# A change to a kernel

A Trainium2 kernel in raw Bass. Each change is traced through the code before it is run; then its result is given, and at the end why.

## The inputs

The reference program's inputs, by name, type and shape:

~~~text
x: float32 [8192, 64]
adj: float32 [8192, 8192]
L0_gnn_W: float32 [64, 64]
L0_gnn_b: float32 [64]
L0_gnn_scale: float32 []
L0_gnn_Wq: float32 [64, 64]
L0_gnn_bq: float32 [64]
L0_gnn_scale_q: float32 []
L0_gnn_Wk: float32 [64, 64]
L0_gnn_bk: float32 [64]
L0_gnn_scale_k: float32 []
L0_gnn_att_bias: float32 []
L0_gnn_att_scale: float32 []
L1_gnn_W: float32 [128, 64]
L1_gnn_b: float32 [64]
~~~

## The kernel

This version passes the check below. Parts that the changes do not touch are left out, as marked.

~~~python
from contextlib import ExitStack
import concourse.bass as bass
from concourse import mybir
F32 = mybir.dt.float32
F16 = mybir.dt.float16
ALU = mybir.AluOpType
ACT = mybir.ActivationFunctionType
AX = mybir.AxisListType
P = 128
N = 8192
D = 64
NT = N // P
S = 512
NB = N // S
T = S // P
STEPS_A = NB * NB
STEPS_B = NB * (NB + 1) // 2
DSLOTS = 4
LOWER = NB * (NB - 1) // 2
RING = 8
AHEAD = 4
CH = 8
NCH = NT // CH
FULL = 32768.0
EPS = 1e-5
(ES, ESQ, ESK, ATT_BIAS, ATT_SCALE) = range(5)
def two_layers(nc, adj_sq, x_nat, x_t, w_t, wqk_t, w1, b1, scalars, out):
    ctx = ExitStack()
    with ctx:
        def sb(name, shape, dt=F32):
            return ctx.enter_context(nc.sbuf_tensor(name, shape, dt))
        def sem(name):
            return ctx.enter_context(nc.semaphore(name))
        def pb(name, shape, dt=F32):
            return ctx.enter_context(nc.psum_tensor(name, shape, dt))
        kst = sb("k_stack", [P, N], F16)
        q1 = sb("q_stack", [P, N], F16)
        q2 = sb("q_stack_swapped", [P, N], F16)
        h = sb("h", [P, NT, D])
        xn = sb("x_then_x1", [P, NT, D])
        nb_a = sb("neighbour_sum_a", [P, NT, D])
        deg_a = sb("degree_a", [P, NT])
        ident = sb("ident", [P, P])
        ident16 = sb("ident16", [P, P], F16)
        fold = sb("fold", [P, D])
        ones = sb("ones", [P, P])
        zero16 = sb("zero16", [P, S], F16)
        w1_sb = sb("w1_sb", [P, D])
        b1_sb = sb("b1_sb", [1, T * D])
        sc_in = sb("scalars_sb", [P, 5])
# ... lines 51 to 57 left out
        bank = [pb(f"bank{i}", [P, 512]) for i in range(8)]
        sc = bank[0:4]
        acc_sup, acc_nb, acc_deg, misc = bank[4:8]
        names = """loaded ones_ready setup_chain
            lin_h_ready sig_h_ready ratio_h_ready factor_h_ready h_ready h_t_ready h_rows_ready
            lin_qk_ready sig_qk_ready ratio_qk_ready factor_qk_ready qk_ready hi_ready lo_ready
            stack_t_ready stacks_a stacks_v prologue_chain exps_ready
# ... lines 65 to 71 left out
        slot_landed = [sem(f"slot_landed{r}") for r in range(RING)]
# ... lines 73 to 78 left out
        with ExitStack() as pro:
            def tmp(name, shape, dt=F32):
                return pro.enter_context(nc.sbuf_tensor(name, shape, dt))
            xt = tmp("x_t_sb", [D + 1, N])
            w_sb = tmp("w_sb", [D + 1, D])
            wqk_sb = tmp("wqk_sb", [D + 1, 2 * D])
            ht = [tmp(f"h_t{i}", [D + 1, CH * P]) for i in range(2)]
# ... lines 86 to 98 left out
            e2 = tmp("exp_pair", [P, CH, 2])
            c2 = tmp("scale_pair", [P, CH, 2])
            c2s = tmp("signed_scale_pair", [P, CH, 2])
            qk32 = [tmp(f"qk32_{i}", [P, CH, 2, D]) for i in range(2)]
            natq = [tmp(f"nat_q{i}", [P, CH, 3, D], F16) for i in range(2)]
            natk = [tmp(f"nat_k{i}", [P, CH, 2, D], F16) for i in range(2)]
            lin_h = bank[0][:, :].rearrange("p (t d) -> p t d", d=D)
            hT = [bank[1], bank[2]]
            lin_qk = [bank[3][:, :].rearrange("p (t c d) -> p t c d", c=2, d=D),
                      bank[4][:, :].rearrange("p (t c d) -> p t c d", c=2, d=D)]
            stk, st1, st2 = (bank[i][:, :].bitcast(F16) for i in (5, 6, 7))
            def pow_into(pool, out_, base, exponent):
                return pool.tensor_tensor(out_, base, exponent, ALU.pow)
            with nc.Block() as block:
                @block.sync
                def _(sp):
                    for dst, src in ((sc_in[:, :], scalars), (w_sb[:, :], w_t), (wqk_sb[:, :], wqk_t),
                                     (xt[0:D, :], x_t), (xn[:, :, :], x_nat), (w1_sb[:, :], w1),
                                     (b1_sb[:, :], b1)):
                        sp.dma_start(dst, src).then_inc(m["loaded"], 16)
                @block.gpsimd
                def _(pool):
                    chain = m["setup_chain"]
                    pool.memset(xt[D:D + 1, :], 1.0).then_inc(m["ones_ready"], 1)
                    pool.drain()
                    for b in range(2):
                        pool.memset(ht[b][D:D + 1, :], 1.0).then_inc(m["ones_ready"], 1)
                        pool.drain()
                    pool.memset(half[:, :], -0.5).then_inc(m["ones_ready"], 1)
                    pool.memset(phalf[:, :], 0.5).then_inc(m["ones_ready"], 1)
                    pool.memset(minus_one[:, :], -1.0).then_inc(m["ones_ready"], 1)
                    pool.memset(one4[:, :], 1.0).then_inc(m["ones_ready"], 1)
                    pool.memset(zero4[:, :], 0.0).then_inc(m["ones_ready"], 1)
                    pool.memset(ident[:, :], 0.0).then_inc(chain, 1)
                    pool.wait_ge(chain, 1)
                    pool.affine_select(out=ident[:, :], in_=ident[:, :], compare_op=ALU.not_equal, fill=1.0,
                                       base=0, pattern=[[-1, P]], channel_multiplier=1).then_inc(chain, 1)
                    pool.wait_ge(chain, 2)
                    pool.tensor_copy(ident16[:, :], ident[:, :]).then_inc(m["ones_ready"], 1)
                    pool.memset(ones[:, :], 1.0).then_inc(m["ones_ready"], 1)
                    pool.memset(zero16[:, :], 0.0).then_inc(m["ones_ready"], 1)
                    pool.memset(fold[:, :], 0.0).then_inc(chain, 1)
                    pool.wait_ge(chain, 3)
                    pool.affine_select(out=fold[:, :], in_=fold[:, :], compare_op=ALU.not_equal, fill=1.0,
                                       base=0, pattern=[[-1, D]], channel_multiplier=1).then_inc(chain, 1)
                    pool.wait_ge(chain, 4)
                    pool.affine_select(out=fold[:, :], in_=fold[:, :], compare_op=ALU.not_equal, fill=1.0,
                                       base=-D, pattern=[[-1, D]], channel_multiplier=1)\
                        .then_inc(m["ones_ready"], 1)
                    pool.memset(nb_a[:, 0:T, :], 0.0).then_inc(m["nb_a_zero"], 1)
                    pool.memset(deg_a[:, 0:T], 0.0).then_inc(m["nb_a_zero"], 1)
                    for n in range(NCH + 1):
                        if n < NCH:
                            pool.wait_ge(m["ratio_h_ready"], n + 1)
                            if n >= 1:
                                pool.wait_ge(m["h_ready"], n)
                            pow_into(pool, fh[:, :], vh[:, :], phalf[:, 0:CH]).then_inc(m["factor_h_ready"], 1)
                        if n >= 1:
                            pool.wait_ge(m["ratio_qk_ready"], n)
                            if n >= 2:
                                pool.wait_ge(m["qk_ready"], n - 1)
                            pow_into(pool, fqk[:, :, :], vqk[:, :, :],
                                     phalf[:, 0:2 * CH].rearrange("p (t c) -> p t c", c=2))\
                                .then_inc(m["factor_qk_ready"], 1)
                @block.tensor
                def _(pe):
                    pe.wait_ge(m["loaded"], 16 * 7)
                    pe.wait_ge(m["ones_ready"], 12)
                    for n in range(NCH + 3):
                        if n < NCH:
                            if n >= 1:
                                pe.wait_ge(m["h_ready"], n)
                            for t in range(CH):
                                c = (n * CH + t) * P
                                mm = pe.matmul(lin_h[:, t, :], xt[:, c:c + P], w_sb[:, :], start=True, stop=True)
                            mm.then_inc(m["lin_h_ready"], 1)
                        if 1 <= n <= NCH:
                            k = n - 1
                            pe.wait_ge(m["h_ready"], k + 1)
                            if k >= 1:
                                pe.wait_ge(m["h_rows_ready"], k)
                            for t in range(CH):
                                mm = pe.transpose(hT[t // 4][0:D, (t % 4) * P:(t % 4 + 1) * P],
                                                  h[:, k * CH + t, :], ident[:, :])
                            mm.then_inc(m["h_t_ready"], 1)
                        if n >= 3:
                            k = n - 3
                            pe.wait_ge(m["hi_ready"], k + 1)
                            pe.wait_ge(m["lo_ready"], k + 1)
                            if k >= 1:
                                pe.wait_ge(m["stacks_a"], k)
                                pe.wait_ge(m["stacks_v"], k)
                            for t in range(CH):
                                o = slice(t * P, (t + 1) * P)
                                pe.transpose(stk[:, o], natk[k % 2][:, t, :, :].rearrange("p c d -> p (c d)"),
                                             ident16[:, :])
                                pe.transpose(st1[:, o], natq[k % 2][:, t, 0:2, :].rearrange("p c d -> p (c d)"),
                                             ident16[:, :])
                                mm = pe.transpose(st2[:, o], natq[k % 2][:, t, 1:3, :]
                                                  .rearrange("p c d -> p (c d)"), ident16[:, :])
                            mm.then_inc(m["stack_t_ready"], 1)
                        if 1 <= n <= NCH:
                            k = n - 1
                            pe.wait_ge(m["h_rows_ready"], k + 1)
                            if k >= 1:
                                pe.wait_ge(m["qk_ready"], k)
                            for t in range(CH):
                                mm = pe.matmul(bank[3 + t // 4][:, (t % 4) * P:(t % 4 + 1) * P],
                                               ht[k % 2][:, t * P:(t + 1) * P], wqk_sb[:, :],
                                               start=True, stop=True)
                            mm.then_inc(m["lin_qk_ready"], 1)
                @block.scalar
                def _(act):
                    act.wait_ge(m["loaded"], 16 * 7)
                    act.activation(ex[:, 0:3], sc_in[:, ES:ESK + 1], ACT.Exp).then_inc(m["exps_ready"], 1)
                    for n in range(NCH + 3):
                        if n < NCH:
                            act.wait_ge(m["lin_h_ready"], n + 1)
                            if n >= 1:
                                act.wait_ge(m["ratio_h_ready"], n)
                            act.activation(sigh[:, :], lin_h[:, :, 0], ACT.Sigmoid)
                            act.activation(sqh[:, :, :], lin_h, ACT.Square).then_inc(m["sig_h_ready"], 1)
                        if 1 <= n <= NCH:
                            k = n - 1
                            act.wait_ge(m["h_t_ready"], k + 1)
                            if k >= 2:
                                act.wait_ge(m["lin_qk_ready"], k - 1)
                            for b in range(2):
                                mm = act.activation(ht[k % 2][0:D, b * 512:(b + 1) * 512], hT[b][0:D, :], ACT.Copy)
                            mm.then_inc(m["h_rows_ready"], 1)
                        if 2 <= n < NCH + 2:
                            k = n - 2
                            act.wait_ge(m["qk_ready"], k + 1)
                            if k >= 2:
                                act.wait_ge(m["stack_t_ready"], k - 1)
                            act.activation(natq[k % 2][:, :, 0, :], qk32[k % 2][:, :, 0, :], ACT.Copy)
                            act.activation(natk[k % 2][:, :, 0, :], qk32[k % 2][:, :, 1, :], ACT.Copy)
                            act.activation(natq[k % 2][:, :, 2, :], qk32[k % 2][:, :, 0, :], ACT.Copy)\
                                .then_inc(m["hi_ready"], 1)
                        if 1 <= n <= NCH:
                            k = n - 1
                            act.wait_ge(m["lin_qk_ready"], k + 1)
                            if k >= 1:
                                act.wait_ge(m["ratio_qk_ready"], k)
                            for b in range(2):
                                act.activation(sigqk[:, 4 * b:4 * b + 4, :], lin_qk[b][:, :, :, 0], ACT.Sigmoid)
                                mm = act.activation(sqqk[:, CH * b:CH * b + CH, :], bank[3 + b][:, :]
                                                    .rearrange("p (t d) -> p t d", d=D), ACT.Square)
                            mm.then_inc(m["sig_qk_ready"], 1)
                        if n >= 3:
                            k = n - 3
                            act.wait_ge(m["stack_t_ready"], k + 1)
                            o = slice(k * CH * P, (k + 1) * CH * P)
                            act.activation(kst[:, o], stk, ACT.Copy)
                            act.activation(q1[:, o], st1, ACT.Copy).then_inc(m["stacks_a"], 1)
                @block.vector
                def _(dve):
                    chain = m["prologue_chain"]
                    done = [0]
                    def then(ins):
                        ins.then_inc(chain, 1)
                        done[0] += 1
                        dve.wait_ge(chain, done[0])
# ... lines 262 to 275 left out
                    for n in range(NCH + 3):
                        if n < NCH:
# ... lines 278 to 285 left out
                            dve.scalar_tensor_tensor(out=vh[:, :], in0=vh[:, :], scalar=-1.0, in1=uh[:, :],
                                                     op0=ALU.add, op1=ALU.mult).then_inc(m["ratio_h_ready"], 1)
                        if 2 <= n < NCH + 2:
                            k = n - 2
                            dve.wait_ge(m["factor_qk_ready"], k + 1)
                            if k >= 2:
                                dve.wait_ge(m["hi_ready"], k - 1)
                            then(dve.tensor_tensor(gqk[:, :, :], fqk[:, :, :], c2[:, :, :], ALU.mult))
                            for b in range(2):
                                dve.tensor_tensor(qk32[k % 2][:, 4 * b:4 * b + 4, :, 1:D], lin_qk[b][:, :, :, 1:D],
                                                  gqk[:, 4 * b:4 * b + 4, :].unsqueeze(3)
                                                  .to_broadcast([P, 4, 2, D - 1]), ALU.mult)
                            dve.tensor_tensor(qk32[k % 2][:, :, :, 0], tqk[:, :, :], c2s[:, :, :], ALU.mult)\
                                .then_inc(m["qk_ready"], 1)
                        if n >= 3:
                            k = n - 3
                            dve.wait_ge(m["stack_t_ready"], k + 1)
                            dve.tensor_copy(q2[:, k * CH * P:(k + 1) * CH * P], st2).then_inc(m["stacks_v"], 1)
                        if n < NCH:
                            dve.wait_ge(m["factor_h_ready"], n + 1)
                            dve.tensor_tensor(h[:, n * CH:(n + 1) * CH, 1:D], lin_h[:, :, 1:D],
                                              fh[:, :].unsqueeze(2).to_broadcast([P, CH, D - 1]), ALU.mult)
                            dve.tensor_copy(h[:, n * CH:(n + 1) * CH, 0], th[:, :]).then_inc(m["h_ready"], 1)
                        if 2 <= n < NCH + 2:
                            k = n - 2
                            dve.wait_ge(m["hi_ready"], k + 1)
                            dve.tensor_tensor(natq[k % 2][:, :, 1, :], qk32[k % 2][:, :, 0, :],
                                              natq[k % 2][:, :, 0, :], ALU.subtract)
                            dve.tensor_tensor(natk[k % 2][:, :, 1, :], qk32[k % 2][:, :, 1, :],
                                              natk[k % 2][:, :, 0, :], ALU.subtract).then_inc(m["lo_ready"], 1)
                        if 1 <= n <= NCH:
                            k = n - 1
                            dve.wait_ge(m["sig_qk_ready"], k + 1)
                            if k >= 1:
                                dve.wait_ge(m["factor_qk_ready"], k)
                            v3 = "p (t c) -> p t c"
                            then(dve.tensor_tensor(tqk[:, :, :], sigqk[:, :, :], e2[:, :, :], ALU.mult))
                            then(dve.tensor_scalar(tqk[:, :, :], tqk[:, :, :], 1.1, None, ALU.add))
                            then(dve.tensor_reduce(uqk[:, :, :].rearrange("p t c -> p (t c)"),
# ... lines 325 to 328 left out
                            dve.scalar_tensor_tensor(out=vqk[:, :, :], in0=vqk[:, :, :], scalar=-1.0,
                                                     in1=uqk[:, :, :], op0=ALU.add, op1=ALU.mult)\
                                .then_inc(m["ratio_qk_ready"], 1)
        ring = sb("adjacency_ring", [P, RING, T, S])
        prod = [sb(f"product{u}", [P, 2, S]) for u in range(2)]
        hs = sb("h_of_step", [P, T, D])
        xs = sb("x1_of_step", [P, T, D])
# ... lines 336 to 355 left out
        def square(idx):
            return adj_sq[bass.ds(idx, 1), :, :].rearrange("s p f -> (s p) f")
        def slot(r):
            return ring[:, r, :, :].rearrange("p t i -> p (t i)")
        def at_reg(i, n):
            return slice(i, i + n) if isinstance(i, int) else bass.ds(i, n)
        def tile_of(sl, t):
            return ring[:, bass.ds(sl, 1), t, :].rearrange("p a i -> p (a i)")
        def value(eng):
            return lambda v: v if isinstance(v, int) else eng.snap(v)
        def upper_count(eng, I):
            return eng.snap(I * (NB - 1) & (NB - 1))
        def squares_before(I):
            return I * (I - 1) >> 1
        def row_of(eng, c, second):
            snap = value(eng)
            if not second:
                return snap(c), snap(c * (NB + 1)), snap(c * (2 * NB - 1) + NB & (2 * NB - 1))
            return snap(c * (NB - 1) + (NB - 1) & (NB - 1)), snap(c * NB + NB), snap(c + 1)
        def pairs_of(eng, count):
            return value(eng)(count + 1 >> 1)
        @block.sync
        def _(sp):
            def relay(k_slot, landed):
                sp.wait_ge(slot_landed[k_slot], landed)
                sp.sem_inc(m["adj_landed"], 1)
            for r in range(RING):
                sp.dma_start(slot(r), adj_sq[r]).then_inc(slot_landed[r], 16)
            for r in range(AHEAD):
                relay(r, 16)
            with sp.Fori(1, STEPS_A // RING) as g:
                for r in range(RING):
                    s = sp.snap(g * RING + r)
                    I = sp.snap((s >> 4) & (NB - 1))
                    at = sp.snap(I * NB + ((s + I) & (NB - 1)), min_val=0, max_val=NB * NB - 1)
                    landed = sp.snap((g + (r + AHEAD) // RING) * 16)
                    used = sp.snap((g - 1) * RING + (r + 3))
                    relay((r + AHEAD) % RING, landed)
                    sp.wait_ge(chunk_used[1], used)
                    sp.dma_start(slot(r), square(at)).then_inc(slot_landed[r], 16)
            sq = sp.alloc_register("square")
            wrap = sp.alloc_register("wrap")
            nxt = sp.alloc_register("next_row")
            late = sp.alloc_register("late")
            sp.reg_mov(sq, 0)
            def issue_b(r, at):
                sp.dma_start(slot(r), square(at)).then_inc(slot_landed[r], 16)
                sp.reg_alu(sq, sq, 1, ALU.add)
                sp.reg_alu(wrap, sq, NB - 1, ALU.bitwise_and)
                sp.reg_alu(wrap, wrap, NB - 1, ALU.add)
                sp.reg_alu(wrap, wrap, 4, ALU.logical_shift_right)
                sp.reg_alu(wrap, wrap, 1, ALU.bitwise_xor)
                sp.reg_alu(nxt, sq, 4, ALU.logical_shift_right)
                sp.reg_alu(late, nxt, NB // 2 - 1, ALU.add)
                sp.reg_alu(late, late, 4, ALU.logical_shift_right)
                sp.reg_alu(late, late, NB, ALU.add)
                sp.reg_alu(nxt, late, nxt, ALU.subtract)
                sp.reg_alu(nxt, nxt, NB + 1, ALU.mult)
                sp.reg_alu(nxt, nxt, sq, ALU.subtract)
                sp.reg_alu(nxt, nxt, wrap, ALU.mult)
                sp.reg_alu(sq, sq, nxt, ALU.add)
            ga = STEPS_A // RING
            for r in range(RING):
                relay((r + AHEAD) % RING, 16 * (ga + (r + AHEAD) // RING))
                sp.wait_ge(chunk_used[1], min((ga - 1) * RING + r + 3, STEPS_A + 1))
                if r == RING - 1:
                    sp.wait_ge(m["deg_reduced"], LOWER)
                issue_b(r, sp.snap(sq, min_val=0, max_val=NB * NB - 1))
            with sp.Fori(0, STEPS_B // RING - 1) as g:
                for r in range(RING):
                    at = sp.snap(sq, min_val=0, max_val=NB * NB - 1)
                    landed = sp.snap((g + (ga + 1) + (r + AHEAD) // RING) * 16)
                    used = sp.snap(g * RING + (r + 3))
                    relay((r + AHEAD) % RING, landed)
                    sp.wait_ge(b_used[1], used)
                    sp.wait_ge(m["deg_added_b"], used)
                    issue_b(r, at)
            for r in range(AHEAD, RING):
                relay(r, 16 * (STEPS_A + STEPS_B) // RING)
        @block.tensor
        def _(pe):
            def scores(s1, kcol, qcol, u):
                for t in (2 * u, 2 * u + 1):
                    pe.wait_ge(prod_ready[t], s1)
                    w = kst[:, bass.ds(kcol + t * P, P)]
                    pe.matmul(sc[t][:, :], w, q1[:, bass.ds(qcol, S)], start=True, stop=False)
                    pe.matmul(sc[t][:, :], w, q2[:, bass.ds(qcol, S)], start=False, stop=True)\
                        .then_inc(scores_ready[t], 1)
            def columns(s1):
                I1 = pe.snap((s1 >> 4) & (NB - 1))
                return pe.snap(((s1 + I1) & (NB - 1)) * S), pe.snap(I1 * S)
            def add_to(acc, lhs, rhs):
                return pe.matmul(acc, lhs, rhs, start=False, stop=False, skip_group_check=True)
            def support(u, t, half_):
                return add_to(acc_sup[D * half_:D * half_ + D, :], hs[:, t, :], prod[u][:, t % 2, :])
            def zero(acc):
                pe.matmul(acc[:, :], zero16[:, 0:P], zero16[:, :], start=True, stop=False, skip_group_check=True)
            def upper(s1):
                kcol, qcol = columns(s1)
                for u in range(2):
                    scores(s1, kcol, qcol, u)
                    pe.wait_ge(values_ready[u], s1)
                    support(u, 2 * u, 0)
                    support(u, 2 * u + 1, 1).then_inc(chunk_used[u], 1)
            def lower(s1):
                kcol, qcol = columns(s1)
                sl = pe.snap((s1 - 1) & (RING - 1))
                for u in range(2):
                    scores(s1, kcol, qcol, u)
                    pe.wait_ge(values_ready[u], s1)
                    for t in (2 * u, 2 * u + 1):
                        add_to(acc_nb[0:D, :], xs[:, t, :], tile_of(sl, t))
                        mm = support(u, t, 1)
                    mm.then_inc(chunk_used[u], 1)
            def take(I, has_lower):
                pe.wait_ge(m["sup_t_ready"], I + 1)
                zero(acc_sup)
                if has_lower:
                    pe.wait_ge(m["nb_t_ready"], I)
                    zero(acc_nb)
            def turn(I, has_lower):
                pe.wait_ge(m["sup_saved"], I + 1)
                for c in range(T):
                    mm = pe.matmul(misc[:, c * D:(c + 1) * D], sup_t[:, c * P:(c + 1) * P], fold[:, :],
                                   start=True, stop=True)
                mm.then_inc(m["sup_nat_ready"], 1)
                if has_lower:
                    pe.wait_ge(m["nb_saved"], I)
                    pe.wait_ge(m["deg_s_ready"], I)
                    for c in range(T):
                        o = slice(c * P, (c + 1) * P)
                        pe.matmul(acc_deg[:, c * D:(c + 1) * D], nb_t[0:D, o], fold[0:D, :], start=True, stop=True)
                        mm = pe.matmul(acc_deg[:, T * D + c:T * D + c + 1], deg_s[:, o], ones[:, 0:1],
                                       start=True, stop=True)
                    mm.then_inc(m["nb_nat_ready"], 1)
            for u in range(2):
                pe.sem_inc(chunk_used[u], 1)
# ... lines 493 to 496 left out
            for t in range(T):
                w = kst[:, t * P:(t + 1) * P]
                pe.matmul(sc[t][:, :], w, q1[:, 0:S], start=True, stop=False)
                pe.matmul(sc[t][:, :], w, q2[:, 0:S], start=False, stop=True).then_inc(scores_ready[t], 1)
            with pe.Fori(0, NB) as d:
                upper(pe.snap(d + 1))
            take(0, False)
            def row_block(I, is_first, is_last):
                uppers = upper_count(pe, I)
                upper(pe.snap(I * NB + 1))
                turn(0 if is_first else pe.snap(I + (NB - 1) & (NB - 1)), not is_first)
                if not is_last:
                    with pe.Fori(1, uppers) as d:
                        upper(pe.snap(I * NB + d + 1))
                with pe.Fori(0, I) as J:
                    lower(pe.snap(I * NB + uppers + J + 1))
                take(I, True)
# ... lines 514 to 521 left out
            def add_square(n, h_):
                sl = pe.snap(n & (RING - 1))
                for u in range(2):
                    pe.wait_ge(b_static[u], n + 1)
                    add_to(acc_nb[0:D, :], x1_set[h_][:, 2 * u, :], tile_of(sl, 2 * u))
                    add_to(acc_nb[D:P, :], x1_set[h_][:, 2 * u + 1, :], prod[u][:, h_, :])\
                        .then_inc(b_used[u], 1)
            def squares(n0, count, first, end):
                with pe.Fori(first, end) as g:
                    n = pe.snap(n0 + g * 2)
                    add_square(n, 0)
                    with pe.If(pe.snap(g * 2 + 1) < count):
                        add_square(pe.snap(n + 1), 1)
            def turn_sums(K):
                pe.wait_ge(m["b_nb_t_ready"], K + 1)
                pe.wait_ge(m["b_nat_saved"], K + 1)
                for t in range(T):
                    pe.matmul(misc[:, t * D:(t + 1) * D], nb_t[:, t * P:(t + 1) * P], fold[:, :],
                              start=True, stop=True)
                zero(acc_nb)
            def turn_degrees(K):
                pe.wait_ge(m["b_deg_s_ready"], K + 1)
                for t in range(T):
                    mm = pe.matmul(misc[:, T * D + t:T * D + t + 1], deg_s[:, t * P:(t + 1) * P], ones[:, 0:1],
                                   start=True, stop=True)
                mm.then_inc(m["b_nat_ready"], 1)
            def turn_cat(done):
                pe.wait_ge(m["cat_ready"], done)
                for t in range(T):
                    mm = pe.transpose(cat_psum[:, t * P:(t + 1) * P], cat[:, t, :], ident[:, :])
                mm.then_inc(m["cat_t_psum"], 1)
            def linear(done):
                pe.wait_ge(m["cat_t_ready"], done)
                pe.matmul(z_psum[:, 0:T * D], ones[0:1, :], b1_sb[:, :], start=True, stop=False,
                          skip_group_check=True)
                for t in range(T):
                    mm = pe.matmul(z_psum[:, t * D:(t + 1) * D], cat_t[:, t, :], w1_sb[:, :], start=False,
                                   stop=t == T - 1, skip_group_check=True)
                mm.then_inc(m["z_ready"], 1)
            def sum_row(c, second, is_first=False):
                K = value(pe)(c * 2 + second)
                _, n0, count = row_of(pe, c, second)
                squares(n0, count, 0, pairs_of(pe, count))
                turn_sums(K)
                if not is_first:
                    turn_cat(K)
                    linear(K)
                turn_degrees(K)
# ... lines 570 to 589 left out
        def _(act):
            def sigmoids(s1, u):
                for t in (2 * u, 2 * u + 1):
                    act.wait_ge(scores_ready[t], s1 + 1)
                    act.activation(sc[t][:, :], sc[t][:, :], ACT.Sigmoid, bias=cst[:, 6:7],
                                   scale=cst[:, 5:6]).then_inc(att_ready[t], 1)
# ... lines 596 to 607 left out
            def take(I, has_lower):
                act.wait_ge(chunk_used[1], I * NB + (NB + 1))
                act.activation(sup_t[:, :], acc_sup[:, :], ACT.Copy).then_inc(m["sup_t_ready"], 1)
                if has_lower:
                    act.activation(nb_t[0:D, :], acc_nb[0:D, :], ACT.Copy).then_inc(m["nb_t_ready"], 1)
# ... lines 613 to 632 left out
            def row_block(I, is_first, is_last):
                uppers = upper_count(act, I)
                step(act.snap(I * NB), I, False)
                save(0 if is_first else act.snap(I + (NB - 1) & (NB - 1)), not is_first)
                if not is_last:
                    with act.Fori(1, uppers) as d:
                        step(act.snap(I * NB + d), act.snap((I + d) & (NB - 1)), False)
                with act.Fori(0, I) as J:
                    step(act.snap(I * NB + uppers + J), J, True)
                take(I, True)
# ... lines 643 to 659 left out
            def squares(I, n0, count, first, end):
                with act.Fori(first, end) as g:
                    n = act.snap(n0 + g * 2)
                    d = act.snap(g * 2)
                    copy_square(n, act.snap((I + d) & (NB - 1)), 0)
                    with act.If(d + 1 < count):
                        copy_square(act.snap(n + 1), act.snap((I + d + 1) & (NB - 1)), 1)
            def take_sums(n0, count):
                act.wait_ge(b_used[1], n0 + count + 2)
                act.activation(nb_t[:, :], acc_nb[:, :], ACT.Copy).then_inc(m["b_nb_t_ready"], 1)
            def save_sums(K, second):
                act.wait_ge(m["b_nat_ready"], K + 2)
                act.wait_ge(m["nat_read"], K + 1)
                act.activation(nat[:, second, :], misc[:, 0:T * D + T], ACT.Copy).then_inc(m["b_nat_saved"], 1)
            def save_cat(done):
                act.wait_ge(m["cat_t_psum"], done + 1)
                act.activation(cat_t[:, :, :], cat_psum[:, :].rearrange("p (t i) -> p t i", t=T), ACT.Copy)\
                    .then_inc(m["cat_t_ready"], 1)
# ... lines 678 to 688 left out
            def sum_row(c, second, before=2):
                K = value(act)(c * 2 + second)
# ... lines 691 to 728 left out
        def _(dve):
            def product(s, sl, u):
                dve.wait_ge(chunk_used[u], s + 1)
                for t in (2 * u, 2 * u + 1):
                    dve.wait_ge(att_ready[t], s + 1)
                    dve.tensor_tensor(prod[u][:, t % 2, :], sc[t][:, :], tile_of(sl, t), ALU.mult)\
                        .then_inc(prod_ready[t], 1)
            def degrees(sl, part, lo=0, hi=S):
                return dve.tensor_reduce(deg_p[:, bass.ds(part, 1), lo:hi].rearrange("p a i -> p (a i)"),
                                         ring[:, bass.ds(sl, 1), :, lo:hi].rearrange("p a t i -> p i (a t)"),
                                         AX.X, ALU.add)
            def upper(s):
                sl = dve.snap(s & (RING - 1))
                dve.wait_ge(m["adj_landed"], s + 1)
                for u in range(2):
                    product(s, sl, u)
            with dve.Fori(0, NB) as J:
                upper(J)
            with dve.Fori(1, NB) as I:
                uppers = upper_count(dve, I)
                with dve.Fori(0, uppers) as d:
                    upper(dve.snap(I * NB + d))
                with dve.Fori(0, I) as J:
                    s = dve.snap(I * NB + uppers + J)
                    n = dve.snap(squares_before(I) + J)
                    sl = dve.snap(s & (RING - 1))
                    part = dve.snap(n & (DSLOTS - 1))
                    dve.wait_ge(m["adj_landed"], s + 1)
                    product(s, sl, 0)
                    dve.wait_ge(m["deg_added"], n + 1)
                    degrees(sl, part, 0, S // 2)
                    product(s, sl, 1)
                    degrees(sl, part, S // 2, S).then_inc(m["deg_reduced"], 1)
            deg_acc = deg_p
            def whole(n):
                return ring[:, bass.ds(n & (RING - 1), 1), :, :].rearrange("p a t i -> p (a t) i")
            def degree_row(c, second):
                K = value(dve)(c * 2 + second)
                _, n0, count = row_of(dve, c, second)
                dve.drain()
                dve.wait_ge(m["adj_landed"], n0 + (STEPS_A + 1))
                dve.tensor_copy(deg_acc[:, :, :], whole(n0)).then_inc(m["deg_added_b"], 1)
                with dve.Fori(1, count + 1) as d:
                    with dve.If(d < count):
                        n = dve.snap(n0 + d)
                        dve.wait_ge(m["adj_landed"], n + (STEPS_A + 1))
                        dve.wait_ge(m["deg_added_b"], n + 2)
                        dve.tensor_tensor(deg_acc[:, :, :], deg_acc[:, :, :], whole(n), ALU.add)\
                            .then_inc(m["deg_added_b"], 1)
                dve.wait_ge(m["deg_added_b"], n0 + count + 2)
                dve.wait_ge(m["b_nat_ready"], K + 1)
                dve.tensor_reduce(deg_s[:, :], deg_acc[:, :, :].rearrange("p t i -> p i t"), AX.X, ALU.add)\
                    .then_inc(m["b_deg_s_ready"], 1)
            dve.sem_inc(m["deg_added_b"], 2)
            dve.wait_ge(m["deg_added"], DSLOTS + LOWER)
            with dve.Fori(0, NB // 2) as c:
                degree_row(c, 0)
                degree_row(c, 1)
        @block.gpsimd
        def _(pool):
            def then(ins):
                pool.drain()
            def row(i):
                return rc[:, i, :]
            def spread(i):
                return rc[:, i, :].unsqueeze(2).to_broadcast([P, T, D])
            def row_sum(buf, out_row):
                w = D // 2
                while w >= 1:
                    dst = buf[:, :, 0:w] if w > 1 else row(out_row).unsqueeze(2)
                    then(pool.tensor_tensor(dst, buf[:, :, 0:w], buf[:, :, w:2 * w], ALU.add))
                    w //= 2
            def kept_sum(src, out_):
                w = D // 2
                then(pool.tensor_tensor(wb[:, :, 0:w], src[:, :, 0:w], src[:, :, w:D], ALU.add))
                while w > 1:
                    w //= 2
                    dst = wb[:, :, 0:w] if w > 1 else out_.unsqueeze(2)
                    then(pool.tensor_tensor(dst, wb[:, :, 0:w], wb[:, :, w:2 * w], ALU.add))
            def layernorm(src, last_out):
                then(pool.tensor_scalar(row(1), row(0), 1.0 / D, None, ALU.mult))
                then(pool.tensor_tensor(wc[:, :, :], src, spread(1), ALU.subtract))
                then(pool.tensor_tensor(wb[:, :, :], wc[:, :, :], wc[:, :, :], ALU.mult))
                row_sum(wb, 2)
                then(pool.tensor_scalar(row(3), row(2), 1.0 / D, EPS, ALU.mult, ALU.add))
                then(pool.tensor_tensor(row(4), row(3), half[:, 0:T], ALU.pow))
                return pool.tensor_tensor(last_out, wc[:, :, :], spread(4), ALU.mult)
# ... lines 816 to 903 left out
def kernel(x, adj, L0_gnn_W, L0_gnn_b, L0_gnn_scale, L0_gnn_Wq, L0_gnn_bq, L0_gnn_scale_q, L0_gnn_Wk, L0_gnn_bk,
# ... lines 905 to 912 left out
    arrays = {
        "adj_sq": np.ascontiguousarray(np.asarray(adj).reshape(NB, S, NB, T, P).transpose(0, 2, 4, 3, 1))
        .reshape(NB * NB, P, T * S),
        "x_nat": np.ascontiguousarray(x.reshape(NT, P, D).transpose(1, 0, 2)),
        "x_t": np.ascontiguousarray(x.T),
        "w_t": np.concatenate([np.asarray(L0_gnn_W).T, np.asarray(L0_gnn_b)[None]]),
        "wqk_t": np.concatenate([np.concatenate([np.asarray(L0_gnn_Wq).T, np.asarray(L0_gnn_Wk).T], 1),
                                 np.concatenate([np.asarray(L0_gnn_bq), np.asarray(L0_gnn_bk)])[None]]),
        "w1": np.ascontiguousarray(np.asarray(L1_gnn_W)),
        "b1": np.ascontiguousarray(np.tile(np.asarray(L1_gnn_b).reshape(1, D), (1, T))),
        "scalars": np.ascontiguousarray(np.broadcast_to(scalars[None], (P, 5))),
    }
    args = [nc.dram_tensor(n, a.shape, F32, kind="ExternalInput").ap() for n, a in arrays.items()]
    out = nc.dram_tensor("x2", (NB, P, T * D), F32, kind="ExternalOutput").ap()
# ... lines 927 to 930 left out
~~~

## The check

Each version is built for the chip and then run in the instruction-level simulator with its race detector on. The run must end, and the outputs must be finite and agree with the reference within bounds. A version can fail by a data race, a semaphore race, a deadlock, NaN or inf, wrong values, a read of memory that it has not written, or a refusal by the build. The simulator fills memory that was never written with NaN and refuses most reads of bytes that still belong to an earlier tile.

## Change 1, to the kernel above

~~~diff
--- before.py
+++ after.py
@@ -19,6 +19,7 @@
 LOWER = NB * (NB - 1) // 2
 RING = 8
 AHEAD = 4
+HEAD = 3
 CH = 8
 NCH = NT // CH
 FULL = 32768.0
@@ -58,7 +59,7 @@
         bank = [pb(f"bank{i}", [P, 512]) for i in range(8)]
         sc = bank[0:4]
         acc_sup, acc_nb, acc_deg, misc = bank[4:8]
-        names = """loaded ones_ready setup_chain
+        names = """loaded x_loaded rest_loaded ones_ready setup_chain
             lin_h_ready sig_h_ready ratio_h_ready factor_h_ready h_ready h_t_ready h_rows_ready
             lin_qk_ready sig_qk_ready ratio_qk_ready factor_qk_ready qk_ready hi_ready lo_ready
             stack_t_ready stacks_a stacks_v prologue_chain exps_ready
@@ -79,6 +80,7 @@
         with ExitStack() as pro:
             def tmp(name, shape, dt=F32):
                 return pro.enter_context(nc.sbuf_tensor(name, shape, dt))
+            ring_head = tmp("ring_head", [P, HEAD, T * S])
             xt = tmp("x_t_sb", [D + 1, N])
             w_sb = tmp("w_sb", [D + 1, D])
             wqk_sb = tmp("wqk_sb", [D + 1, 2 * D])
@@ -104,6 +106,7 @@
             natk = [tmp(f"nat_k{i}", [P, CH, 2, D], F16) for i in range(2)]
             lin_h = bank[0][:, :].rearrange("p (t d) -> p t d", d=D)
             hT = [bank[1], bank[2]]
+            lin_sb = [tmp(f"lin_qk_sb{i}", [P, CH, 2, D]) for i in range(2)]
             lin_qk = [bank[3][:, :].rearrange("p (t c d) -> p t c d", c=2, d=D),
                       bank[4][:, :].rearrange("p (t c d) -> p t c d", c=2, d=D)]
             stk, st1, st2 = (bank[i][:, :].bitcast(F16) for i in (5, 6, 7))
@@ -112,15 +115,18 @@
             with nc.Block() as block:
                 @block.sync
                 def _(sp):
-                    for dst, src in ((sc_in[:, :], scalars), (w_sb[:, :], w_t), (wqk_sb[:, :], wqk_t),
-                                     (xt[0:D, :], x_t), (xn[:, :, :], x_nat), (w1_sb[:, :], w1),
-                                     (b1_sb[:, :], b1)):
+                    for dst, src in ((sc_in[:, :], scalars), (w_sb[:, :], w_t), (xt[:, 0:CH * P], x_t[:, 0:CH * P]),
+                                     (wqk_sb[:, :], wqk_t)):
                         sp.dma_start(dst, src).then_inc(m["loaded"], 16)
+                    sp.dma_start(xt[:, CH * P:N], x_t[:, CH * P:N]).then_inc(m["x_loaded"], 16)
+                    for dst, src in ((w1_sb[:, :], w1), (b1_sb[:, :], b1), (xn[:, :, :], x_nat)):
+                        sp.dma_start(dst, src).then_inc(m["rest_loaded"], 16)
+                    for r in range(HEAD):
+                        sp.dma_start(ring_head[:, r, :], adj_sq[r]).then_inc(slot_landed[r], 16)
+                    sp.wait_ge(m["rest_loaded"], 16 * 3)
                 @block.gpsimd
                 def _(pool):
                     chain = m["setup_chain"]
-                    pool.memset(xt[D:D + 1, :], 1.0).then_inc(m["ones_ready"], 1)
-                    pool.drain()
                     for b in range(2):
                         pool.memset(ht[b][D:D + 1, :], 1.0).then_inc(m["ones_ready"], 1)
                         pool.drain()
@@ -162,10 +168,12 @@
                                 .then_inc(m["factor_qk_ready"], 1)
                 @block.tensor
                 def _(pe):
-                    pe.wait_ge(m["loaded"], 16 * 7)
-                    pe.wait_ge(m["ones_ready"], 12)
+                    pe.wait_ge(m["loaded"], 16 * 4)
+                    pe.wait_ge(m["ones_ready"], 11)
                     for n in range(NCH + 3):
                         if n < NCH:
+                            if n == 1:
+                                pe.wait_ge(m["x_loaded"], 16)
                             if n >= 1:
                                 pe.wait_ge(m["h_ready"], n)
                             for t in range(CH):
@@ -174,13 +182,14 @@
                             mm.then_inc(m["lin_h_ready"], 1)
                         if 1 <= n <= NCH:
                             k = n - 1
-                            pe.wait_ge(m["h_ready"], k + 1)
+                            pe.wait_ge(m["h_rows_ready"], k + 1)
                             if k >= 1:
-                                pe.wait_ge(m["h_rows_ready"], k)
+                                pe.wait_ge(m["sig_qk_ready"], k)
                             for t in range(CH):
-                                mm = pe.transpose(hT[t // 4][0:D, (t % 4) * P:(t % 4 + 1) * P],
-                                                  h[:, k * CH + t, :], ident[:, :])
-                            mm.then_inc(m["h_t_ready"], 1)
+                                mm = pe.matmul(bank[3 + t // 4][:, (t % 4) * P:(t % 4 + 1) * P],
+                                               ht[k % 2][:, t * P:(t + 1) * P], wqk_sb[:, :],
+                                               start=True, stop=True)
+                            mm.then_inc(m["lin_qk_ready"], 1)
                         if n >= 3:
                             k = n - 3
                             pe.wait_ge(m["hi_ready"], k + 1)
@@ -197,19 +206,18 @@
                                 mm = pe.transpose(st2[:, o], natq[k % 2][:, t, 1:3, :]
                                                   .rearrange("p c d -> p (c d)"), ident16[:, :])
                             mm.then_inc(m["stack_t_ready"], 1)
-                        if 1 <= n <= NCH:
-                            k = n - 1
-                            pe.wait_ge(m["h_rows_ready"], k + 1)
+                        if n < NCH:
+                            k = n
+                            pe.wait_ge(m["h_ready"], k + 1)
                             if k >= 1:
-                                pe.wait_ge(m["qk_ready"], k)
+                                pe.wait_ge(m["h_rows_ready"], k)
                             for t in range(CH):
-                                mm = pe.matmul(bank[3 + t // 4][:, (t % 4) * P:(t % 4 + 1) * P],
-                                               ht[k % 2][:, t * P:(t + 1) * P], wqk_sb[:, :],
-                                               start=True, stop=True)
-                            mm.then_inc(m["lin_qk_ready"], 1)
+                                mm = pe.transpose(hT[t // 4][0:D, (t % 4) * P:(t % 4 + 1) * P],
+                                                  h[:, k * CH + t, :], ident[:, :])
+                            mm.then_inc(m["h_t_ready"], 1)
                 @block.scalar
                 def _(act):
-                    act.wait_ge(m["loaded"], 16 * 7)
+                    act.wait_ge(m["loaded"], 16 * 4)
                     act.activation(ex[:, 0:3], sc_in[:, ES:ESK + 1], ACT.Exp).then_inc(m["exps_ready"], 1)
                     for n in range(NCH + 3):
                         if n < NCH:
@@ -220,12 +228,17 @@
                             act.activation(sqh[:, :, :], lin_h, ACT.Square).then_inc(m["sig_h_ready"], 1)
                         if 1 <= n <= NCH:
                             k = n - 1
-                            act.wait_ge(m["h_t_ready"], k + 1)
+                            act.wait_ge(m["lin_qk_ready"], k + 1)
+                            if k >= 1:
+                                act.wait_ge(m["ratio_qk_ready"], k)
                             if k >= 2:
-                                act.wait_ge(m["lin_qk_ready"], k - 1)
+                                act.wait_ge(m["qk_ready"], k - 1)
                             for b in range(2):
-                                mm = act.activation(ht[k % 2][0:D, b * 512:(b + 1) * 512], hT[b][0:D, :], ACT.Copy)
-                            mm.then_inc(m["h_rows_ready"], 1)
+                                act.activation(sigqk[:, 4 * b:4 * b + 4, :], lin_qk[b][:, :, :, 0], ACT.Sigmoid)
+                                act.activation(sqqk[:, CH * b:CH * b + CH, :], bank[3 + b][:, :]
+                                               .rearrange("p (t d) -> p t d", d=D), ACT.Square)
+                                mm = act.activation(lin_sb[k % 2][:, 4 * b:4 * b + 4, :, :], lin_qk[b], ACT.Copy)
+                            mm.then_inc(m["sig_qk_ready"], 1)
                         if 2 <= n < NCH + 2:
                             k = n - 2
                             act.wait_ge(m["qk_ready"], k + 1)
@@ -235,22 +248,20 @@
                             act.activation(natk[k % 2][:, :, 0, :], qk32[k % 2][:, :, 1, :], ACT.Copy)
                             act.activation(natq[k % 2][:, :, 2, :], qk32[k % 2][:, :, 0, :], ACT.Copy)\
                                 .then_inc(m["hi_ready"], 1)
-                        if 1 <= n <= NCH:
-                            k = n - 1
-                            act.wait_ge(m["lin_qk_ready"], k + 1)
-                            if k >= 1:
-                                act.wait_ge(m["ratio_qk_ready"], k)
-                            for b in range(2):
-                                act.activation(sigqk[:, 4 * b:4 * b + 4, :], lin_qk[b][:, :, :, 0], ACT.Sigmoid)
-                                mm = act.activation(sqqk[:, CH * b:CH * b + CH, :], bank[3 + b][:, :]
-                                                    .rearrange("p (t d) -> p t d", d=D), ACT.Square)
-                            mm.then_inc(m["sig_qk_ready"], 1)
                         if n >= 3:
                             k = n - 3
                             act.wait_ge(m["stack_t_ready"], k + 1)
                             o = slice(k * CH * P, (k + 1) * CH * P)
                             act.activation(kst[:, o], stk, ACT.Copy)
                             act.activation(q1[:, o], st1, ACT.Copy).then_inc(m["stacks_a"], 1)
+                        if n < NCH:
+                            k = n
+                            act.wait_ge(m["h_t_ready"], k + 1)
+                            if k >= 2:
+                                act.wait_ge(m["lin_qk_ready"], k - 1)
+                            for b in range(2):
+                                mm = act.activation(ht[k % 2][0:D, b * 512:(b + 1) * 512], hT[b][0:D, :], ACT.Copy)
+                            mm.then_inc(m["h_rows_ready"], 1)
                 @block.vector
                 def _(dve):
                     chain = m["prologue_chain"]
@@ -291,33 +302,21 @@
                             if k >= 2:
                                 dve.wait_ge(m["hi_ready"], k - 1)
                             then(dve.tensor_tensor(gqk[:, :, :], fqk[:, :, :], c2[:, :, :], ALU.mult))
-                            for b in range(2):
-                                dve.tensor_tensor(qk32[k % 2][:, 4 * b:4 * b + 4, :, 1:D], lin_qk[b][:, :, :, 1:D],
-                                                  gqk[:, 4 * b:4 * b + 4, :].unsqueeze(3)
-                                                  .to_broadcast([P, 4, 2, D - 1]), ALU.mult)
+                            dve.tensor_tensor(qk32[k % 2][:, :, :, 1:D], lin_sb[k % 2][:, :, :, 1:D],
+                                              gqk[:, :, :].unsqueeze(3).to_broadcast([P, CH, 2, D - 1]), ALU.mult)
                             dve.tensor_tensor(qk32[k % 2][:, :, :, 0], tqk[:, :, :], c2s[:, :, :], ALU.mult)\
                                 .then_inc(m["qk_ready"], 1)
-                        if n >= 3:
-                            k = n - 3
-                            dve.wait_ge(m["stack_t_ready"], k + 1)
-                            dve.tensor_copy(q2[:, k * CH * P:(k + 1) * CH * P], st2).then_inc(m["stacks_v"], 1)
                         if n < NCH:
                             dve.wait_ge(m["factor_h_ready"], n + 1)
                             dve.tensor_tensor(h[:, n * CH:(n + 1) * CH, 1:D], lin_h[:, :, 1:D],
                                               fh[:, :].unsqueeze(2).to_broadcast([P, CH, D - 1]), ALU.mult)
                             dve.tensor_copy(h[:, n * CH:(n + 1) * CH, 0], th[:, :]).then_inc(m["h_ready"], 1)
-                        if 2 <= n < NCH + 2:
-                            k = n - 2
-                            dve.wait_ge(m["hi_ready"], k + 1)
-                            dve.tensor_tensor(natq[k % 2][:, :, 1, :], qk32[k % 2][:, :, 0, :],
-                                              natq[k % 2][:, :, 0, :], ALU.subtract)
-                            dve.tensor_tensor(natk[k % 2][:, :, 1, :], qk32[k % 2][:, :, 1, :],
-                                              natk[k % 2][:, :, 0, :], ALU.subtract).then_inc(m["lo_ready"], 1)
                         if 1 <= n <= NCH:
                             k = n - 1
                             dve.wait_ge(m["sig_qk_ready"], k + 1)
                             if k >= 1:
                                 dve.wait_ge(m["factor_qk_ready"], k)
+                                dve.wait_ge(m["qk_ready"], k)
                             v3 = "p (t c) -> p t c"
                             then(dve.tensor_tensor(tqk[:, :, :], sigqk[:, :, :], e2[:, :, :], ALU.mult))
                             then(dve.tensor_scalar(tqk[:, :, :], tqk[:, :, :], 1.1, None, ALU.add))
@@ -329,6 +328,17 @@
                             dve.scalar_tensor_tensor(out=vqk[:, :, :], in0=vqk[:, :, :], scalar=-1.0,
                                                      in1=uqk[:, :, :], op0=ALU.add, op1=ALU.mult)\
                                 .then_inc(m["ratio_qk_ready"], 1)
+                        if n >= 3:
+                            k = n - 3
+                            dve.wait_ge(m["stack_t_ready"], k + 1)
+                            dve.tensor_copy(q2[:, k * CH * P:(k + 1) * CH * P], st2).then_inc(m["stacks_v"], 1)
+                        if 2 <= n < NCH + 2:
+                            k = n - 2
+                            dve.wait_ge(m["hi_ready"], k + 1)
+                            dve.tensor_tensor(natq[k % 2][:, :, 1, :], qk32[k % 2][:, :, 0, :],
+                                              natq[k % 2][:, :, 0, :], ALU.subtract)
+                            dve.tensor_tensor(natk[k % 2][:, :, 1, :], qk32[k % 2][:, :, 1, :],
+                                              natk[k % 2][:, :, 0, :], ALU.subtract).then_inc(m["lo_ready"], 1)
         ring = sb("adjacency_ring", [P, RING, T, S])
         prod = [sb(f"product{u}", [P, 2, S]) for u in range(2)]
         hs = sb("h_of_step", [P, T, D])
@@ -379,7 +389,7 @@
             def relay(k_slot, landed):
                 sp.wait_ge(slot_landed[k_slot], landed)
                 sp.sem_inc(m["adj_landed"], 1)
-            for r in range(RING):
+            for r in range(HEAD, RING):
                 sp.dma_start(slot(r), adj_sq[r]).then_inc(slot_landed[r], 16)
             for r in range(AHEAD):
                 relay(r, 16)
@@ -914,7 +924,7 @@
         "adj_sq": np.ascontiguousarray(np.asarray(adj).reshape(NB, S, NB, T, P).transpose(0, 2, 4, 3, 1))
         .reshape(NB * NB, P, T * S),
         "x_nat": np.ascontiguousarray(x.reshape(NT, P, D).transpose(1, 0, 2)),
-        "x_t": np.ascontiguousarray(x.T),
+        "x_t": np.concatenate([x.T, np.ones((1, N), x.dtype)]),
         "w_t": np.concatenate([np.asarray(L0_gnn_W).T, np.asarray(L0_gnn_b)[None]]),
         "wqk_t": np.concatenate([np.concatenate([np.asarray(L0_gnn_Wq).T, np.asarray(L0_gnn_Wk).T], 1),
                                  np.concatenate([np.asarray(L0_gnn_bq), np.asarray(L0_gnn_bk)])[None]]),
~~~

### Trace

1. Hunks in order.
- `HEAD = 3`; new semaphores `x_loaded`, `rest_loaded`.
- `ring_head` [P,3,2048] becomes the first prologue buffer; `lin_sb` is two [P,8,2,64] buffers.
- sync: 4 loads on `loaded`, the rest of `xt` on `x_loaded`, 3 on `rest_loaded`, 3 squares into `ring_head` on `slot_landed[0..2]`.
- gpsimd: the memset of row D of `xt` goes.
- tensor: waits 64 and 11, `x_loaded` at n=1, q/k matmuls earlier, h transposes moved to k=n at the end.
- scalar: sigmoid/square moved up with a copy to `lin_sb`; `h_rows` moved to the end with k=n.
- vector: `qk32` from `lin_sb`; new wait `qk_ready` k; `q2` and low parts at the end.
- main sync: first DMA loop from 3. Host: `x_t` gains a ones row.

2. Loads. The source is now [65, 8192] with the ones row, so `xt[:, 0:CH * P]` and `xt[:, CH * P:N]` fill all 65 rows, columns 0–1023 and 1024–8191. Is the first matmul early? The four `loaded` DMAs sum to 64, and `pe.wait_ge(m["loaded"], 16 * 4)` needs the full count, which the Trainium skill's DMA page gives as meaning landed. Trip n=1 reads column 1024 on, behind `pe.wait_ge(m["x_loaded"], 16)`. ACT's Exp reads `sc_in`, also within the 64.

3. `ones_ready`: ht 2, five constants make 7, `ident16` 8, `ones` 9, `zero16` 10, `fold` 11. PE's wait of 11 is the exact total. Lines 262–275 (start of the vector stream) are left out, so whether they wait on `ones_ready` or `loaded` cannot be seen; the diff does not alter them.

4. Who waits for `w1_sb`, `b1_sb`, `xn`? No printed prologue compute reads them; sync holds at `sp.wait_ge(m["rest_loaded"], 16 * 3)` before its block ends, and their readers belong to the next block.

5. Does `ring_head` coincide with slots 0–2? It is the first allocation inside `pro`; `ring` is the first `sb` after `pro` closes, so both begin at the same stack top. Each `ring_head` row is 2048·4 = 8192 bytes, and so is `slot(r)` (4·512·4). Rows 0, 1, 2 lie on slots 0, 1, 2. Nothing else in the prologue owns those bytes. The DMAs may still be in flight after the prologue; `relay(r, 16)` for r=0..3 waits each `slot_landed` before raising `adj_landed`, and DVE waits `adj_landed` s+1. Slots 3–7 are issued by the new loop with the same counts, so each semaphore still gets exactly one first 16. The first reuse of slot 0, at g=1, follows relay and `chunk_used[1]`.

6. Space, in bytes per partition. Persistent printed buffers: 3·16384 stacks, 3·16384 for h, xn, nb_a, and about 4130 small: near 102,430. Prologue printed: 24576 + 32768 + 256 + 512 + 8192 (ht) + 8192 (qk32) + 6144 + 4096 + 8192 (lin_sb) = 92,928, plus about 200 for the pairs. Lines 51–57 and 86–98 are left out; `sqh` and `sqqk` by use are 2048 and 4096, the rest look like small statistics. The estimate is near 202,500 against about 208 KiB. The exact total cannot be formed, but the margin is about 10 KiB.

7. Deadlock, first trips. n=0: PE lin_h0, ACT sig_h 1, DVE ratio_h 1, pool factor_h 1, DVE h_ready 1, PE transposes give h_t_ready 1, ACT h_rows_ready 1. n=1: PE lin_h1, q/k 0 (h_rows 1), lin_qk 1; ACT sig_h 2, sig_qk 1; DVE ratio_h 2, h_ready 2 (pool factor_h1 needs ratio_h 2, h_ready 1), ratio_qk 1; PE transposes 1 need h_ready 2, h_rows 1; ACT h_rows 2. Pool then does factor_qk 1.
n=2: PE q/k 1 needs h_rows 2, sig_qk 1. ACT sig_qk 2 needs ratio_qk 1. DVE `qk32` 0 needs factor_qk 1, giving qk_ready 1; h_ready 3; ratio_qk 2 needs sig_qk 2, factor_qk 1, qk_ready 1. ACT hi 1; DVE lo 1 last. ACT's h_rows 3 needs h_t 3, which PE gives after h_ready 3.

8. Middle and tail. n=3: PE q/k 2 needs h_rows 3, sig_qk 2; stack 0 needs hi 1, lo 1, both from trip 2. ACT's stacks_a needs stack_t 1, which does not depend on ACT's own trip. DVE: qk_ready 2, h_ready 4, ratio_qk 3, q2 0, lo 2 after hi 2. n=8: no lin_h or transposes; q/k 7 needs h_rows 8 from trip 7; stack 5. n=10: stack 7 needs hi 8 and lo 8 from trip 9, stacks_a 7 and stacks_v 7 from trip 9. No cycle appears; pool's last trip n=8 takes ratio_qk 8 and qk_ready 7, given by DVE trip 8 before its ratio step.

9. PSUM banks 3 and 4. Now PE rewrites them on `sig_qk_ready` k instead of `qk_ready`. Does DVE still read them? The only printed DVE reads were replaced by `lin_sb`. ACT's increment sits on the last copy after both sigmoids and squares, and the Trainium skill's PSUM page calls the ScalarE queue strict FIFO. ACT reads begin only after the last q/k matmul. Lines 325–328 are hidden inside a reduction and cannot be checked.

10. Banks 1 and 2: transposes of k wait `h_rows_ready` k, the end of ACT's read of k−1. Bank 0: lin_h n waits h_ready n, itself downstream of ACT's reads. Banks 5–7 keep both `stacks_a` and `stacks_v` waits.

11. SBUF reuse. `ht[k % 2]` is overwritten on lin_qk k−1, meaning matmuls k−2 are done. `lin_sb[k % 2]` is overwritten on `qk_ready` k−1, the last reader being `qk32` k−2; for k=2 the value 1 covers reader 0. It is read for k behind factor_qk k+1, reached through pool, ratio_qk and sig_qk k+1, after the copy. `sigqk`/`sqqk` wait ratio_qk k.

12. Is `tqk` lost, since the ratio step follows `qk32`? Trip n consumes `tqk` of n−2, then `dve.wait_ge(m["qk_ready"], k)` with k=n−1 covers that reader before the new `tqk` is written. `fqk` is rewritten by pool only on qk_ready; `vqk` by DVE only on factor_qk k. `qk32` waits hi k−1; its other reader, low part k−2, is covered through lo, PE's stack_t and the q2 wait of the previous trip. `natq`/`natk` wait stack_t k−1, with the low-part reader behind the same chain.

13. Operand rules: the merged multiply is [P,8,2,63] with three free dimensions, both inputs SBUF from partition 0; `lin_sb` halves and `lin_qk[b]` are both [P,4,2,64]. Legal on the sides shown.

14. Weighing: no fault follows from the printed lines. The riskiest new access is the read of slots 0–2 filled under another name, closed by `relay(r, 16)` and the equal start address; next is bank 3/4 reuse, closed by `sig_qk_ready` on the last copy. The residual doubt is hidden waits and the space total. The forecast is a pass.

Verdict before the run: it passes the check (chance of passing: 82 in 100).

### Result

The version read memory that it had not written, or went out of bounds.

~~~text
RuntimeError: Attempt to read data for sbuf tensor adjacency_ring (id: 58) accessed memory that's potentially conflicting with
  - ring_head (line 82, 
~~~

## Why change 1 failed

Another version passed the same check. Against the failing version:

~~~diff
--- before.py
+++ after.py
@@ -19,7 +19,7 @@
 LOWER = NB * (NB - 1) // 2
 RING = 8
 AHEAD = 4
-HEAD = 3
+HEAD = RING - 1 - N // (T * S)
 CH = 8
 NCH = NT // CH
 FULL = 32768.0
@@ -34,6 +34,7 @@
             return ctx.enter_context(nc.semaphore(name))
         def pb(name, shape, dt=F32):
             return ctx.enter_context(nc.psum_tensor(name, shape, dt))
+        ring = sb("adjacency_ring", [P, RING, T, S])
         kst = sb("k_stack", [P, N], F16)
         q1 = sb("q_stack", [P, N], F16)
         q2 = sb("q_stack_swapped", [P, N], F16)
@@ -80,8 +81,8 @@
         with ExitStack() as pro:
             def tmp(name, shape, dt=F32):
                 return pro.enter_context(nc.sbuf_tensor(name, shape, dt))
-            ring_head = tmp("ring_head", [P, HEAD, T * S])
-            xt = tmp("x_t_sb", [D + 1, N])
+            xt = ring[0:D + 1, HEAD:RING - 1, :, :].rearrange("p r t i -> p (r t i)")
+            qk32_at = ring[:, RING - 1, :, :].rearrange("p t i -> p (t i)")
             w_sb = tmp("w_sb", [D + 1, D])
             wqk_sb = tmp("wqk_sb", [D + 1, 2 * D])
             ht = [tmp(f"h_t{i}", [D + 1, CH * P]) for i in range(2)]
@@ -101,7 +102,8 @@
             e2 = tmp("exp_pair", [P, CH, 2])
             c2 = tmp("scale_pair", [P, CH, 2])
             c2s = tmp("signed_scale_pair", [P, CH, 2])
-            qk32 = [tmp(f"qk32_{i}", [P, CH, 2, D]) for i in range(2)]
+            qk32 = [qk32_at[:, i * CH * 2 * D:(i + 1) * CH * 2 * D].rearrange("p (t c d) -> p t c d", c=2, d=D)
+                    for i in range(2)]
             natq = [tmp(f"nat_q{i}", [P, CH, 3, D], F16) for i in range(2)]
             natk = [tmp(f"nat_k{i}", [P, CH, 2, D], F16) for i in range(2)]
             lin_h = bank[0][:, :].rearrange("p (t d) -> p t d", d=D)
@@ -122,7 +124,7 @@
                     for dst, src in ((w1_sb[:, :], w1), (b1_sb[:, :], b1), (xn[:, :, :], x_nat)):
                         sp.dma_start(dst, src).then_inc(m["rest_loaded"], 16)
                     for r in range(HEAD):
-                        sp.dma_start(ring_head[:, r, :], adj_sq[r]).then_inc(slot_landed[r], 16)
+                        sp.dma_start(ring[:, r, :, :].rearrange("p t i -> p (t i)"), adj_sq[r]).then_inc(slot_landed[r], 16)
                     sp.wait_ge(m["rest_loaded"], 16 * 3)
                 @block.gpsimd
                 def _(pool):
@@ -339,7 +341,6 @@
                                               natq[k % 2][:, :, 0, :], ALU.subtract)
                             dve.tensor_tensor(natk[k % 2][:, :, 1, :], qk32[k % 2][:, :, 1, :],
                                               natk[k % 2][:, :, 0, :], ALU.subtract).then_inc(m["lo_ready"], 1)
-        ring = sb("adjacency_ring", [P, RING, T, S])
         prod = [sb(f"product{u}", [P, 2, S]) for u in range(2)]
         hs = sb("h_of_step", [P, T, D])
         xs = sb("x1_of_step", [P, T, D])
~~~

The three prologue DMAs write `ring_head[:, r, :]`, a buffer opened on `pro`. After `pro` closes, `ring = sb("adjacency_ring", [P, RING, T, S])` takes bytes that overlap it. The main block then fills only `for r in range(HEAD, RING)`, so nothing writes slots 0 to 2 under the name `adjacency_ring` before their first read. The message refuses a read of `adjacency_ring` because its bytes still belong to `ring_head`. It does not name the reading instruction; likely it is the vector engine's `tile_of(sl, t)` multiply at step 0.

The deciding rule is the check's own: it refuses most reads of bytes that still belong to an earlier tile. The earlier kernel overlaid `ring` on prologue buffers too. There `for r in range(RING)` loaded each of the eight slots through `slot(r)` before that slot was first read.

The repair allocates `ring` ahead of `pro`, sends the early squares into `ring[:, r, :, :]`, and removes the late allocation. Data and reader then share one live tensor, which cures the fault.

On a chip (not run) `relay(r, 16)` still waits for each load, and a row and a slot are both 8192 bytes. If both buffers start at one address, as the allocation order suggests, the values would be right, so likely only the checker objects.

The trace in hindsight. Step 5 went wrong. It saw the hand-over of bytes and closed it with "Rows 0, 1, 2 lie on slots 0, 1, 2", taking an equal address for a legal read. Step 14 then ranked this as the riskiest access and closed it by `relay(r, 16)` and the equal start address. A semaphore orders a write before a read; it does not change which tensor owns the bytes.

The text of the check already said that most reads of bytes still belonging to an earlier tile are refused. Asking who writes slots 0 to 2 as `ring` before the first multiply would have shown nobody: the prologue writes them as `ring_head`, the main loop starts at `HEAD`, and the first reuse of slot 0 comes only at g=1.

These counts hold on recount: 64 for `loaded`, 11 for `ones_ready`, 92,928 bytes of printed prologue buffers.

To carry over. When a change loads data early into a temporary buffer and reads it later through another tensor laid over the same bytes, check that the bytes are written under the reader's own live allocation; matching addresses and a semaphore wait do not satisfy this check.
